# A change to a kernel

A Trainium2 kernel in raw Bass. Each change is traced through the code before it is run; then its result is given, and at the end why.

## The inputs

The reference program's inputs, by name, type and shape:

~~~text
L0_attn_x: float32 [8, 1024, 256]
L0_attn_Wg: float32 [4, 256, 256]
L0_attn_bg: float32 [4, 256]
L0_attn_Wv: float32 [4, 256, 256]
L0_attn_bv: float32 [4, 256]
L0_attn_Wd: float32 [4, 256, 256]
L0_attn_bd: float32 [4, 256]
L0_attn_gate_W: float32 [256, 4]
L0_ffn_ln_g: float32 [256]
L0_ffn_ln_b: float32 [256]
L0_ffn_bn_g: float32 [256]
L0_ffn_bn_b: float32 [256]
L0_ffn_bn_mean: float32 [256]
L0_ffn_bn_var: float32 [256]
L0_ffn_Wr: float32 [256, 8]
L0_ffn_br: float32 [8]
L0_ffn_W_down: float32 [8, 256, 64]
L0_ffn_b_down: float32 [8, 64]
L0_ffn_W_up: float32 [8, 64, 256]
L0_ffn_b_up: float32 [8, 256]
~~~

## The kernel

This version passes the check below. Parts that the changes do not touch are left out, as marked.

~~~python
from collections import namedtuple
from contextlib import ExitStack
import concourse.bass as bass
from concourse import mybir
ALU = mybir.AluOpType
ACT = mybir.ActivationFunctionType
AX = mybir.AxisListType
F32 = mybir.dt.float32
F16 = mybir.dt.float16
I32 = mybir.dt.int32
P = 128
EPS = 1e-5
X_SCALE = 2.0 ** 11
W_SCALE = 2.0 ** 8
H_SCALE = 2.0 ** 6
Q_W = 1 / (X_SCALE * W_SCALE)
GATE, DECAY, VALUE = range(3)
KINDS = (GATE, DECAY, VALUE)
STEPS = 24
BANKS = 3
CHUNK = 512
Batch = namedtuple("Batch", "n par")
def mixer_kernel(nc, x, Wg, bg, Wv, bv, Wd, bd, gate_W, ln_g, ln_b, bn_g, bn_b, bn_mean, bn_var,
                 Wr, br, W_down, b_down, W_up, b_up, out):
    B, S, D = x.shape
    M = Wg.shape[0]
    E, _, H = W_down.shape
    KT = D // P
    T = S // P
    C = S // CHUNK
    PLANES = M * KT
    EVAC = PLANES * 3 * C
    ADDS = PLANES - KT
    assert KT == 2 and T == 8 and C == 2 and M == 4 and 2 * H == P and PLANES * 3 == STEPS
    assert EVAC % BANKS == 0 and B % 2 == 0
    BIAS = {GATE: 0, VALUE: PLANES, DECAY: 2 * PLANES}
    LN_G, LN_B, BN_G, BN_B, BN_MEAN, BN_VAR = (3 * PLANES + KT * j for j in range(6))
    B_DOWN = BN_VAR + KT
    VECS = B_DOWN + E
    UP1 = KT * 2 * P
    UP2 = UP1 + D
    HB = UP2 + D
    EXPERT = HB + 2
    x_t = x.rearrange("b (t p) d -> b p t d", p=P)
    out_t = out.rearrange("b (t p) d -> b p t d", p=P)
    comb_dram = nc.dram_tensor("comb_dram", [2, M * S], F32, kind="Internal").ap()
    with ExitStack() as ctx:
        def sb(name, shape, dt=F32):
            return ctx.enter_context(nc.sbuf_tensor(name, shape, dt))
        def sem(name):
            return ctx.enter_context(nc.semaphore(name))
# ... lines 52 to 64 left out
        ones = sb("ones", [P, P])
        neg_half = sb("neg_half", [P, T])
# ... lines 67 to 70 left out
        small = sb("small", [P, 8, KT])
        x_in = sb("x_in", [P, 2, T, D])
        resid = sb("resid", [P, T, D])
        normed = sb("normed", [P, T, D])
# ... lines 75 to 92 left out
        moments = {k: sb("moments_" + k, [P, 5, T]) for k in "xaty"}
        root_in = {k: sb("root_in_" + k, [P, T]) for k in "xaty"}
        root = {k: sb("root_" + k, [P, T]) for k in "xaty"}
        mul_by = {k: sb("mul_by_" + k, [P, T]) for k in "xty"}
        add_to = {k: sb("add_to_" + k, [P, T]) for k in "xty"}
        shift_a = sb("shift_a", [P, T])
        logit = sb("logit", [P, T, M])
        beats = sb("beats", [P, 6, T])
# ... lines 101 to 105 left out
        share = sb("share", [P, T, M])
        comb = sb("comb", [P, M, T])
        comb_rows = sb("comb_rows", [M * T, P])
        u_sums = sb("u_sums", [P, KT, C])
# ... lines 110 to 114 left out
        ps_main = ctx.enter_context(nc.psum_tensor("ps_main", [P, BANKS, CHUNK], F32))
        ps_aux = ctx.enter_context(nc.psum_tensor("ps_aux", [P, 4, CHUNK], F32))
        ps_misc = ctx.enter_context(nc.psum_tensor("ps_misc", [P, CHUNK], F32))
# ... lines 118 to 126 left out
        rows_zero, pool_consts = sem("rows_zero"), sem("pool_consts")
# ... lines 128 to 130 left out
        bn_root_in, bn_root, prep_link = sem("bn_root_in"), sem("bn_root"), sem("prep_link")
# ... lines 132 to 138 left out
        summed = sem("summed")
        x_loaded = sem("x_loaded")
        x_link = sem("x_link")
        x_root_in, x_root, x_scale = sem("x_root_in"), sem("x_root"), sem("x_scale")
        x_normed, x_turned = sem("x_normed"), sem("x_turned")
        xh_ready, xl_ready = sem("xh_ready"), sem("xl_ready")
        gates_done, mix_link, margin_ready = sem("gates_done"), sem("mix_link"), sem("margin_ready")
        share_ready, comb_ready, comb_turned = sem("share_ready"), sem("comb_ready"), sem("comb_turned")
        comb_copied, comb_saved = sem("comb_copied"), sem("comb_saved")
        comb_loaded = [sem(f"comb_loaded{m}") for m in range(M)]
        a_turned, a_link, a_root_in, a_root = sem("a_turned"), sem("a_link"), sem("a_root_in"), sem("a_root")
        t_free, t_ready, t_link = sem("t_free"), sem("t_ready"), sem("t_link")
        t_root_in, t_root, u_scale, u_ready, u_turned = (
            sem("t_root_in"), sem("t_root"), sem("u_scale"), sem("u_ready"), sem("u_turned"))
        uh_ready, ul_ready = sem("uh_ready"), sem("ul_ready")
        route_link, z_ready, route_done = sem("route_link"), sem("z_ready"), sem("route_done")
        delta_ready, sig_ready, index_ready = sem("delta_ready"), sem("sig_ready"), sem("index_ready")
# ... lines 156 to 160 left out
        MIX_LINKS, ROUTE_LINKS, STAT_LINKS, Y_LINKS = 11, 12, 4, 7
        def iterations(eng, run):
            def turn(j, r):
                return Batch(2 * j + r, r % 2)
            run(turn(0, 0), turn(0, 1), None)
            with eng.Fori(0, B // 2 - 1) as j:
                for r in (1, 2):
                    run(turn(j, r), turn(j, r + 1), turn(j, r - 1))
            run(turn(0, B - 1), None, turn(0, B - 2))
            run(None, None, turn(0, B - 1))
        def chunk(c):
            return slice(c * CHUNK, (c + 1) * CHUNK)
        def tile(t):
            return slice(t * P, (t + 1) * P)
# ... lines 175 to 259 left out
        def _(pool):
            pool.memset(ident[:], 0.0).then_inc(ident_zero, 1)
            pool.wait_ge(ident_zero, 1)
            pool.affine_select(out=ident[:], in_=ident[:], compare_op=ALU.not_equal, fill=1.0, base=0,
                               pattern=[[-1, P]], channel_multiplier=1).then_inc(ident_ready, 1)
            pool.memset(neg_half[:], -0.5).then_inc(pool_consts, 1)
            pool.memset(ones[:], 1.0).then_inc(pool_consts, 1)
            for m in range(M):
                pool.memset(rank_init[:, :, m], float(M - 1 - m)).then_inc(pool_consts, 1)
            for e in range(E):
                pool.memset(order8[:, e:e + 1], float(E - e)).then_inc(pool_consts, 1)
            def power(key, ready, done, n):
                pool.wait_ge(ready, n + 1)
                pool.tensor_tensor(root[key][:], root_in[key][:], neg_half[:], ALU.pow).then_inc(done, 1)
            pool.wait_ge(pool_consts, 2 + M + E)
            power("x", x_root_in, x_root, 0)
            pool.wait_ge(bn_root_in, 1)
            pool.tensor_tensor(small[:, 1], small[:, 0], neg_half[:, 0:KT], ALU.pow).then_inc(bn_root, 1)
            def multiply(bt, p):
                pool.wait_ge(main_read, EVAC * bt.n + 6 * p + 6)
                pool.tensor_tensor(value_s[:, p % 2], gate_s[:, p % 2], value_s[:, p % 2], ALU.mult
                                   ).then_inc(input_ready, 1)
            def add(bt, p):
                pool.wait_ge(weighed, PLANES * bt.n + p + 1)
                if p >= 2 * KT:
                    pool.wait_ge(summed, ADDS * bt.n + p - 2 * KT + 1)
                a = acc[:, bt.par, p % KT]
                pool.tensor_tensor(a, a, hid[:, p % 4], ALU.add).then_inc(summed, 1)
            def run(bt, nx, pv):
                for s in range(STEPS):
                    p, k = divmod(s, 3)
                    if k == 0:
                        if p >= 2 + KT and bt:
                            add(bt, p - 2)
                        if p < 2 and pv:
                            add(pv, PLANES - 2 + p)
                    if k == 2 and bt:
                        multiply(bt, p)
                    if s == 7 and pv:
                        power("a", a_root_in, a_root, pv.n)
                    if s == 10 and pv:
                        power("t", t_root_in, t_root, pv.n)
                    if s == 13 and nx:
                        power("x", x_root_in, x_root, nx.n)
                    if s == 22 and pv:
                        power("y", y_root_in, y_root, pv.n)
            iterations(pool, run)
        @block.scalar
        def _(act):
            def mixer_high(m):
                act.wait_ge(w_loaded[m], 48)
                act.activation(w_hi[:, 3 * m:3 * m + 3], w_stage[:, m % 2], ACT.Copy, scale=W_SCALE
                               ).then_inc(w_hi_ready, 1)
            def normalise_x(nx, first):
                act.wait_ge(x_scale, 2 * nx.n + 2)
                for t in range(T):
                    ins = act.activation(normed[:, t], x_in[:, nx.par, t], ACT.Identity,
                                         bias=add_to["x"][:, t:t + 1], scale=mul_by["x"][:, t:t + 1])
                ins.then_inc(x_normed, 1)
            def high_x(nx):
                act.wait_ge(x_turned, nx.n + 1)
                for k in range(KT):
                    for c in range(C):
                        act.activation(xh[:, nx.par, k, chunk(c)], ps_aux[:, C * k + c], ACT.Copy
                                       ).then_inc(xh_ready, 1)
            def shares(nx):
                act.wait_ge(margin_ready, nx.n + 1)
                act.activation(share[:], margin[:], ACT.Sigmoid).then_inc(share_ready, 1)
            def evacuate(bt, p, kind, first):
                m, half = divmod(p, KT)
                col = BIAS[kind] + KT * m + half
                if kind == GATE and not (first and p < 2):
                    act.wait_ge(input_ready, PLANES * bt.n + p - 1)
                if kind == DECAY and not (first and p < 2):
                    act.wait_ge(scanned, PLANES * bt.n + p - 1)
                buf = {GATE: gate_s, DECAY: decay_s, VALUE: value_s}[kind]
                for c in range(C):
                    n = 6 * p + 2 * kind + c
                    act.wait_ge(main_filled, EVAC * bt.n + n + 1)
                    act.activation(buf[:, p % 2, chunk(c)], ps_main[:, n % BANKS],
                                   ACT.Tanh if kind == VALUE else ACT.Sigmoid,
                                   bias=vecs[:, col:col + 1], scale=Q_W).then_inc(main_read, 1)
                if kind == VALUE:
                    act.wait_ge(main_read, EVAC * bt.n + 6 * p + 4)
                    act.activation(decay_s[:, p % 2], decay_s[:, p % 2], ACT.Copy, bias=0.001, scale=0.998
                                   ).then_inc(decay_ready, 1)
            def normalise_t(pv):
                act.wait_ge(u_scale, 2 * pv.n + 2)
                for t in range(T):
                    ins = act.activation(normed[:, t], resid[:, t], ACT.Identity,
                                         bias=add_to["t"][:, t:t + 1], scale=mul_by["t"][:, t:t + 1])
                ins.then_inc(u_ready, 1)
            def high_u(pv):
                act.wait_ge(u_turned, pv.n + 1)
                for k in range(KT):
                    for c in range(C):
                        act.activation(uh[:, k, chunk(c)], ps_aux[:, C * k + c], ACT.Copy,
                                       accum_out=u_sums[:, k, c:c + 1]).then_inc(uh_ready, 1)
            def router_sigmoids(pv):
                act.wait_ge(delta_ready, pv.n + 1)
                act.activation(r8[:, 1], r8[:, 0], ACT.Sigmoid)
                act.activation(r8[:, 2], r8[:, 0], ACT.Sigmoid, scale=-1.0).then_inc(sig_ready, 1)
            def hidden(pv):
                act.wait_ge(down_done, pv.n + 1)
                for c in range(C):
                    act.activation(h32[:, chunk(c)], ps_aux[:, c], ACT.Relu,
                                   bias=expert[:, HB:HB + 2].bitcast(F32), scale=Q_W * H_SCALE
                                   ).then_inc(h_ready, 1)
                for c in range(C):
                    act.wait_ge(h_ready, C * pv.n + c + 1)
                    act.activation(up_in1[:, chunk(c)], h32[:, chunk(c)], ACT.Copy).then_inc(hh_ready, 1)
            mixer_high(0)
            act.wait_ge(gw_loaded, 16)
            act.activation(gw_hi[:], gw_stage[:], ACT.Copy, scale=W_SCALE).then_inc(w_hi_ready, 1)
            first = Batch(0, 0)
            normalise_x(first, True)
            high_x(first)
            mixer_high(1)
            shares(first)
            act.wait_ge(vecs_ready, 1)
            def run(bt, nx, pv):
                for s in range(STEPS):
                    p, kind = divmod(s, 3)
                    if bt:
                        evacuate(bt, p, kind, pv is None)
                    if not pv and s in (2, 8):
                        mixer_high(2 + (s == 8))
                    if pv:
                        if s == 11:
                            normalise_t(pv)
                        if s == 13:
                            high_u(pv)
                        if s == 16:
                            router_sigmoids(pv)
                        if s == 19:
                            hidden(pv)
                    if nx:
                        if s == 14:
                            if pv:
                                act.wait_ge(u_turned, pv.n + 1)
                            else:
                                act.wait_ge(x_turned, 1)
                            normalise_x(nx, False)
                        if s == 16:
                            high_x(nx)
                        if s == 18:
                            shares(nx)
            iterations(act, run)
        @block.vector
        def _(dve):
            def linker(sem_, base):
                count = [0]
                def link(ins):
                    count[0] += 1
                    ins.then_inc(sem_, 1)
                    dve.wait_ge(sem_, base + count[0])
                link.count = count
                return link
            def moments_of(key, rows, link):
                for t in range(T):
                    ins = dve.bn_stats(out=stats[key][:, t], in_=rows(t))
                link(ins)
                even, odd = stats[key][:, :, 0:3], stats[key][:, :, 3:6]
                mom = moments[key]
                dve.tensor_tensor(mom[:, 0], even[:, :, 1], odd[:, :, 1], ALU.add)
                dve.tensor_tensor(mom[:, 1], even[:, :, 2], odd[:, :, 2], ALU.add)
                link(dve.tensor_tensor(mom[:, 2], even[:, :, 1], odd[:, :, 1], ALU.subtract))
                link(dve.tensor_tensor(mom[:, 3], mom[:, 2], mom[:, 2], ALU.mult))
                link(dve.scalar_tensor_tensor(mom[:, 4], mom[:, 3], D / 4, mom[:, 1], ALU.mult, ALU.add))
            def mixer_low(m):
                dve.wait_ge(w_hi_ready, m + 1 + (m > 0))
                dve.scalar_tensor_tensor(w_lo[:, 3 * m:3 * m + 3].rearrange("p a k e -> p (a k e)"),
                                         w_stage[:, m % 2].rearrange("p a k e -> p (a k e)"), W_SCALE,
                                         w_hi[:, 3 * m:3 * m + 3].rearrange("p a k e -> p (a k e)"),
                                         ALU.mult, ALU.subtract).then_inc(w_lo_ready, 1)
            def x_moments(nx):
                dve.wait_ge(x_loaded, 16 * nx.n + 16)
                link = linker(x_link, STAT_LINKS * nx.n)
                moments_of("x", lambda t: x_in[:, nx.par, t], link)
                assert link.count[0] == STAT_LINKS
                dve.tensor_scalar(root_in["x"][:], moments["x"][:, 4], 1 / D, EPS, ALU.mult, ALU.add
                                  ).then_inc(x_root_in, 1)
            def scales(key, root_ready, n, done):
                dve.wait_ge(root_ready, n + 1)
                dve.tensor_scalar(mul_by[key][:], root[key][:], X_SCALE, None, ALU.mult).then_inc(done, 1)
                dve.wait_ge(done, 2 * n + 1)
                dve.scalar_tensor_tensor(add_to[key][:], moments[key][:, 0], -0.5, mul_by[key][:],
                                         ALU.mult, ALU.mult).then_inc(done, 1)
            def low_x(nx):
                for k in range(KT):
                    for c in range(C):
                        dve.wait_ge(xh_ready, KT * C * nx.n + C * k + c + 1)
                        dve.tensor_tensor(xl[:, nx.par, k, chunk(c)], ps_aux[:, C * k + c],
                                          xh[:, nx.par, k, chunk(c)], ALU.subtract).then_inc(xl_ready, 1)
            def rank_mixers(nx):
                link = linker(mix_link, MIX_LINKS * nx.n)
                dve.wait_ge(gates_done, nx.n + 1)
# ... lines 457 to 479 left out
            def weights_of(nx):
                dve.wait_ge(share_ready, nx.n + 1)
                dve.tensor_tensor(comb[:].rearrange("p m t -> p t m"), share[:], chosen[:], ALU.mult
                                  ).then_inc(comb_ready, 1)
            def copy_weights(nx, first):
                dve.wait_ge(comb_turned, nx.n + 1)
                if not first:
                    dve.wait_ge(comb_saved, 16 * nx.n)
                dve.tensor_copy(comb_rows[:], ps_comb).then_inc(comb_copied, 1)
            def scan(bt, p, first):
                dve.wait_ge(decay_ready, PLANES * bt.n + p + 1)
                dve.wait_ge(input_ready, PLANES * bt.n + p + 1)
                if p >= 2 * KT + 2:
                    dve.wait_ge(summed, ADDS * bt.n + p - 5)
                elif p < 4 and not first:
                    dve.wait_ge(summed, ADDS * bt.n + p - 3)
                dve.tensor_tensor_scan(hid[:, p % 4], decay_s[:, p % 2], value_s[:, p % 2], 0.0,
                                       ALU.mult, ALU.add).then_inc(scanned, 1)
            def weigh(bt, p):
                m, half = divmod(p, KT)
                dve.wait_ge(scanned, PLANES * bt.n + p + 1)
                if half == 0:
                    dve.wait_ge(comb_loaded[m], 16 * bt.n + 16)
                dst = acc[:, bt.par, half] if m == 0 else hid[:, p % 4]
                dve.tensor_tensor(dst, hid[:, p % 4], comb_all[:, m], ALU.mult).then_inc(weighed, 1)
            def a_moments(pv):
                dve.wait_ge(a_turned, pv.n + 1)
                link = linker(a_link, STAT_LINKS * pv.n)
                moments_of("a", lambda t: ps_tok[:, t], link)
                dve.tensor_scalar(root_in["a"][:], moments["a"][:, 4], 1 / D, EPS, ALU.mult, ALU.add
                                  ).then_inc(a_root_in, 1)
            def residual(pv):
                dve.wait_ge(a_root, pv.n + 1)
                dve.wait_ge(t_free, pv.n + 1)
                link = linker(t_link, STAT_LINKS * pv.n)
                dve.scalar_tensor_tensor(shift_a[:], moments["a"][:, 0], 0.5, root["a"][:], ALU.mult, ALU.mult)
                for t in range(T):
                    ins = dve.scalar_tensor_tensor(resid[:, t], ps_tok[:, t], root["a"][:, t:t + 1],
                                                   x_in[:, pv.par, t], ALU.mult, ALU.add)
                ins.then_inc(t_ready, 1)
                dve.wait_ge(t_ready, pv.n + 1)
                moments_of("t", lambda t: resid[:, t], link)
                dve.tensor_scalar(root_in["t"][:], moments["t"][:, 4], (1.0 + EPS) / D, EPS * EPS, ALU.mult, ALU.add
                                  ).then_inc(t_root_in, 1)
            def low_u(pv):
                for k in range(KT):
                    for c in range(C):
                        dve.wait_ge(uh_ready, KT * C * pv.n + C * k + c + 1)
                        dve.tensor_tensor(ul[:, k, chunk(c)], ps_aux[:, C * k + c], uh[:, k, chunk(c)],
                                          ALU.subtract).then_inc(ul_ready, 1)
            def route_in(pv):
                link = linker(route_link, ROUTE_LINKS * pv.n)
                link(dve.tensor_tensor(z_mean[:, 0], u_sums[:, :, 0], u_sums[:, :, 1], ALU.add))
                link(dve.tensor_tensor(z_mean[:, 1], z_mean[:, 0], route_mul[:], ALU.mult))
                link(dve.tensor_tensor(z_mean[:, 2], z_mean[:, 1], route_add[:], ALU.add))
                for k in range(KT):
                    ins = dve.tensor_scalar(z_all[:, k], ones[:], z_mean[:, 2, k:k + 1], None, ALU.mult)
                ins.then_inc(z_ready, 1)
            def route_logits(pv):
                link = linker(route_link, ROUTE_LINKS * pv.n + 3)
                dve.wait_ge(route_done, pv.n + 1)
                link(dve.tensor_tensor(r8[:, 3], ps_route, br_all[:], ALU.add))
                link(dve.tensor_reduce(r1[:, 0:1], r8[:, 3], AX.X, ALU.max))
                dve.tensor_scalar(r8[:, 0], r8[:, 3], r1[:, 0:1], None, ALU.subtract).then_inc(delta_ready, 1)
            def route_pick(pv):
                link = linker(route_link, ROUTE_LINKS * pv.n + 5)
                dve.wait_ge(sig_ready, pv.n + 1)
# ... lines 547 to 558 left out
            def low_h(pv):
                dve.wait_ge(hh_ready, C * pv.n + C)
                dve.tensor_copy(up_in2[0:H, :], up_in1[0:H, :])
                dve.tensor_tensor(up_in1[H:P, :], h32[H:P, :], up_in1[H:P, :], ALU.subtract
                                  ).then_inc(up_in_ready, 1)
            def y_moments(pv):
                link = linker(y_link, Y_LINKS * pv.n)
                dve.wait_ge(up_done, pv.n + 1)
                dve.scalar_tensor_tensor(r1[:, 6:7], r1[:, 5:6], 1 / D, r1[:, 5:6], ALU.mult, ALU.mult)
                moments_of("y", lambda t: ps_tok[:, t], link)
                dve.tensor_scalar(root_in["y"][:], moments["y"][:, 4], r1[:, 6:7], EPS, ALU.mult, ALU.add
                                  ).then_inc(y_root_in, 1)
            def finish(pv):
                link = linker(y_link, Y_LINKS * pv.n + STAT_LINKS)
                dve.wait_ge(y_root, pv.n + 1)
                link(dve.tensor_scalar(mul_by["y"][:], root["y"][:], r1[:, 5:6], None, ALU.mult))
                dve.scalar_tensor_tensor(add_to["y"][:], moments["y"][:, 0], 0.5, mul_by["y"][:], ALU.mult, ALU.mult)
                for t in range(T):
                    ins = dve.scalar_tensor_tensor(resid[:, t], ps_tok[:, t], mul_by["y"][:, t:t + 1],
                                                   resid[:, t], ALU.mult, ALU.add)
                link(ins)
                link(dve.tensor_tensor(add_to["y"][:], add_to["y"][:], shift_a[:], ALU.add))
                for t in range(T):
                    ins = dve.tensor_scalar(resid[:, t], resid[:, t], add_to["y"][:, t:t + 1], None, ALU.subtract)
                ins.then_inc(out_ready, 1)
            first = Batch(0, 0)
            dve.memset(up_in2[H:P, :], 0.0)
            dve.memset(experts[H:P, :, UP2:HB], 0.0).then_inc(rows_zero, 1)
            dve.wait_ge(rows_zero, 1)
            for row in (64, 96):
                dve.memset(up_in2[row:row + 1, :], H_SCALE).then_inc(consts, 1)
            x_moments(first)
            scales("x", x_root, 0, x_scale)
            mixer_low(0)
            dve.wait_ge(w_hi_ready, 2)
            dve.scalar_tensor_tensor(gw_lo[:], gw_stage[:], W_SCALE, gw_hi[:], ALU.mult, ALU.subtract
                                     ).then_inc(consts, 1)
            dve.wait_ge(vecs_turned, 1)
            dve.tensor_copy(vecs[:], ps_vecs).then_inc(vecs_ready, 1)
            low_x(first)
            dve.wait_ge(pool_consts, 2 + M + E)
            rank_mixers(first)
            mixer_low(1)
            weights_of(first)
            copy_weights(first, True)
            def prepare_router():
                link = linker(prep_link, 0)
                dve.wait_ge(vecs_ready, 1)
                v = {k: vecs[:, c:c + KT] for k, c in (("g", LN_G), ("b", LN_B), ("bg", BN_G), ("bb", BN_B),
                                                       ("mean", BN_MEAN), ("var", BN_VAR))}
                dve.tensor_scalar(small[:, 0], v["var"], EPS, None, ALU.add).then_inc(bn_root_in, 1)
                dve.wait_ge(bn_root, 1)
                link(dve.tensor_tensor(small[:, 2], small[:, 1], v["bg"], ALU.mult))
                link(dve.tensor_tensor(small[:, 3], v["b"], v["mean"], ALU.subtract))
                link(dve.tensor_tensor(small[:, 4], small[:, 3], small[:, 2], ALU.mult))
                link(dve.tensor_tensor(route_add[:], small[:, 4], v["bb"], ALU.add))
                link(dve.scalar_tensor_tensor(route_mul[:], small[:, 2], 1 / (X_SCALE * S), v["g"], ALU.mult, ALU.mult))
                return link
            def prepare_experts(link):
# ... lines 618 to 640 left out
                dve.tensor_scalar(experts[:, :, HB:HB + 2].bitcast(F32).rearrange("p e a -> p (e a)"), r8[:, 0],
                                  H_SCALE, None, ALU.mult).then_inc(experts_ready, 1)
            def run(bt, nx, pv):
                for s in range(STEPS):
                    p, k = divmod(s, 3)
                    at = (bt, p - 1) if p >= 1 else (pv, PLANES - 1)
                    if at[0] and k == 1:
                        scan(*at, pv is None)
                    if at[0] and k == 2:
                        weigh(*at)
                    if not pv:
                        if s == 2:
                            mixer_low(2)
                        if s == 3:
                            prep = prepare_router()
                        if s == 8:
                            mixer_low(3)
                        if s == 9:
                            prepare_experts(prep)
                    if pv:
                        if s == 5:
                            a_moments(pv)
                        if s == 8:
                            residual(pv)
                        if s == 11:
                            scales("t", t_root, pv.n, u_scale)
                        if s == 13:
                            low_u(pv)
                        if s == 14:
                            route_in(pv)
                        if s == 16:
                            route_logits(pv)
                            route_pick(pv)
                        if s == 19:
                            low_h(pv)
                        if s == 21:
                            y_moments(pv)
                        if s == 23:
                            finish(pv)
                    if nx:
                        if s == 12:
                            x_moments(nx)
                        if s == 14:
                            scales("x", x_root, nx.n, x_scale)
                        if s == 16:
                            low_x(nx)
                        if s == 18:
                            rank_mixers(nx)
                        if s == 19:
                            weights_of(nx)
                        if s == 20:
                            copy_weights(nx, False)
            iterations(dve, run)
        @block.tensor
        def _(pe):
            def turn_rows(rows_of, done):
                for k in range(KT):
                    for t in range(T):
                        ins = pe.transpose(ps_aux[:, C * k + t // 4, tile(t % 4)],
                                           normed[:, t, k * P:(k + 1) * P], ident[:])
                ins.then_inc(done, 1)
            def turn_x(nx):
                pe.wait_ge(x_normed, nx.n + 1)
                turn_rows(normed, x_turned)
            def gates(nx):
                pe.wait_ge(xh_ready, KT * C * (nx.n + 1))
                pe.wait_ge(xl_ready, KT * C * (nx.n + 1))
                for t in range(T):
                    n = 0
                    for k in range(KT):
                        for a, b in ((xh, gw_hi), (xh, gw_lo), (xl, gw_hi)):
                            ins = pe.matmul(ps_gates[:, M * t:M * (t + 1)], a[:, nx.par, k, tile(t)], b[:, k],
                                            start=(n == 0), stop=(n == 3 * KT - 1))
                            n += 1
                ins.then_inc(gates_done, 1)
            def turn_weights(nx):
                pe.wait_ge(comb_ready, nx.n + 1)
                pe.transpose(ps_comb, comb[:].rearrange("p m t -> p (m t)"), ident[:]).then_inc(comb_turned, 1)
# ... lines 719 to 737 left out
            def turn_a(pv):
                pe.wait_ge(summed, ADDS * pv.n + ADDS)
                for t in range(T):
                    for k in range(KT):
                        ins = pe.transpose(ps_tok[:, t, k * P:(k + 1) * P], acc[:, pv.par, k, tile(t)], ident[:])
                ins.then_inc(a_turned, 1)
            def turn_u(pv):
                pe.wait_ge(u_ready, pv.n + 1)
                turn_rows(normed, u_turned)
            def route(pv):
                pe.wait_ge(z_ready, pv.n + 1)
                for k in range(KT):
                    ins = pe.matmul(ps_route, z_all[:, k], wr[:, k], start=(k == 0), stop=(k == KT - 1))
                ins.then_inc(route_done, 1)
            def down(pv):
                pe.wait_ge(expert_loaded, 16 * pv.n + 16)
                pe.wait_ge(ul_ready, KT * C * (pv.n + 1))
                for c in range(C):
                    i = 0
                    for k in range(KT):
                        for part, v in ((0, uh), (1, uh), (0, ul)):
                            ins = pe.matmul(ps_aux[:, c], expert[:, (2 * k + part) * P:(2 * k + part + 1) * P],
                                            v[:, k, chunk(c)], start=(i == 0), stop=(i == 3 * KT - 1))
                            i += 1
                ins.then_inc(down_done, 1)
            def up(pv):
                pe.wait_ge(up_in_ready, pv.n + 1)
                for t in range(T):
                    pe.matmul(ps_tok[:, t], up_in1[:, tile(t)], expert[:, UP1:UP2], start=True, stop=False)
                    ins = pe.matmul(ps_tok[:, t], up_in2[:, tile(t)], expert[:, UP2:HB], start=False, stop=True)
                ins.then_inc(up_done, 1)
# ... lines 769 to 772 left out
            turn_x(first)
            pe.wait_ge(vecs_ready, 1)
            pe.wait_ge(consts, 3)
            gates(first)
            turn_weights(first)
            def hidden_bias():
                pe.wait_ge(experts_loaded, 16 * 8)
                pe.wait_ge(misc_loaded, 32)
                pe.wait_ge(comb_copied, 1)
                for e in range(E):
                    for k in range(KT):
                        ins = pe.matmul(ps_bias[:, e:e + 1], down_stage[:, e, k], vecs[:, LN_B + k:LN_B + k + 1],
                                        start=(k == 0), stop=(k == KT - 1))
                ins.then_inc(bias_turned, 1)
            def run(bt, nx, pv):
                for s in range(STEPS):
                    p, kind = divmod(s, 3)
                    if not pv and s == 6:
                        hidden_bias()
                    if pv:
                        if s == 5:
                            turn_a(pv)
                        if s == 12:
                            turn_u(pv)
                        if s == 15:
                            route(pv)
                        if s == 18:
                            down(pv)
                        if s == 21:
                            up(pv)
                    if nx:
                        if s == 15:
                            if pv:
                                pe.wait_ge(ul_ready, KT * C * (pv.n + 1))
                            turn_x(nx)
                        if s == 17:
                            gates(nx)
                        if s == 20:
                            turn_weights(nx)
                    if bt:
                        product(bt, p, kind, pv is None)
            iterations(pe, run)
_INS = ["L0_attn_x", "L0_attn_Wg", "L0_attn_bg", "L0_attn_Wv", "L0_attn_bv", "L0_attn_Wd", "L0_attn_bd",
# ... lines 816 to 818 left out
def kernel(**inputs):
# ... lines 820 to 824 left out
    for name in _INS:
        a = np.ascontiguousarray(inputs[name])
        arrays[f"in_{name}"] = a
        args.append(nc.dram_tensor(f"in_{name}", a.shape, mybir.dt.from_np(a.dtype), kind="ExternalInput").ap())
    shape = inputs["L0_attn_x"].shape
    args.append(nc.dram_tensor("out", shape, F32, kind="ExternalOutput").ap())
# ... lines 831 to 834 left out
~~~

## The check

Each version is built for the chip and then run in the instruction-level simulator with its race detector on. The run must end, and the outputs must be finite and agree with the reference within bounds. A version can fail by a data race, a semaphore race, a deadlock, NaN or inf, wrong values, a read of memory that it has not written, or a refusal by the build. The simulator fills memory that was never written with NaN and refuses most reads of bytes that still belong to an earlier tile.

## Change 1, to the kernel above

~~~diff
--- before.py
+++ after.py
@@ -94,7 +94,8 @@
         root_in = {k: sb("root_in_" + k, [P, T]) for k in "xaty"}
         root = {k: sb("root_" + k, [P, T]) for k in "xaty"}
         mul_by = {k: sb("mul_by_" + k, [P, T]) for k in "xty"}
-        add_to = {k: sb("add_to_" + k, [P, T]) for k in "xty"}
+        mean = {k: sb("mean_" + k, [P, T]) for k in "xt"}
+        add_y = sb("add_y", [P, T])
         shift_a = sb("shift_a", [P, T])
         logit = sb("logit", [P, T, M])
         beats = sb("beats", [P, 6, T])
@@ -139,7 +140,7 @@
         summed = sem("summed")
         x_loaded = sem("x_loaded")
         x_link = sem("x_link")
-        x_root_in, x_root, x_scale = sem("x_root_in"), sem("x_root"), sem("x_scale")
+        x_root_in, x_root, x_scaled = sem("x_root_in"), sem("x_root"), sem("x_scaled")
         x_normed, x_turned = sem("x_normed"), sem("x_turned")
         xh_ready, xl_ready = sem("xh_ready"), sem("xl_ready")
         gates_done, mix_link, margin_ready = sem("gates_done"), sem("mix_link"), sem("margin_ready")
@@ -148,8 +149,8 @@
         comb_loaded = [sem(f"comb_loaded{m}") for m in range(M)]
         a_turned, a_link, a_root_in, a_root = sem("a_turned"), sem("a_link"), sem("a_root_in"), sem("a_root")
         t_free, t_ready, t_link = sem("t_free"), sem("t_ready"), sem("t_link")
-        t_root_in, t_root, u_scale, u_ready, u_turned = (
-            sem("t_root_in"), sem("t_root"), sem("u_scale"), sem("u_ready"), sem("u_turned"))
+        t_root_in, t_root, t_scaled, u_ready, u_turned = (
+            sem("t_root_in"), sem("t_root"), sem("t_scaled"), sem("u_ready"), sem("u_turned"))
         uh_ready, ul_ready = sem("uh_ready"), sem("ul_ready")
         route_link, z_ready, route_done = sem("route_link"), sem("z_ready"), sem("route_done")
         delta_ready, sig_ready, index_ready = sem("delta_ready"), sem("sig_ready"), sem("index_ready")
@@ -273,8 +274,9 @@
                 pool.tensor_tensor(root[key][:], root_in[key][:], neg_half[:], ALU.pow).then_inc(done, 1)
             pool.wait_ge(pool_consts, 2 + M + E)
             power("x", x_root_in, x_root, 0)
-            pool.wait_ge(bn_root_in, 1)
-            pool.tensor_tensor(small[:, 1], small[:, 0], neg_half[:, 0:KT], ALU.pow).then_inc(bn_root, 1)
+            def bn_power():
+                pool.wait_ge(bn_root_in, 1)
+                pool.tensor_tensor(small[:, 1], small[:, 0], neg_half[:, 0:KT], ALU.pow).then_inc(bn_root, 1)
             def multiply(bt, p):
                 pool.wait_ge(main_read, EVAC * bt.n + 6 * p + 6)
                 pool.tensor_tensor(value_s[:, p % 2], gate_s[:, p % 2], value_s[:, p % 2], ALU.mult
@@ -286,23 +288,25 @@
                 a = acc[:, bt.par, p % KT]
                 pool.tensor_tensor(a, a, hid[:, p % 4], ALU.add).then_inc(summed, 1)
             def run(bt, nx, pv):
-                for s in range(STEPS):
-                    p, k = divmod(s, 3)
-                    if k == 0:
-                        if p >= 2 + KT and bt:
-                            add(bt, p - 2)
-                        if p < 2 and pv:
-                            add(pv, PLANES - 2 + p)
-                    if k == 2 and bt:
+                if pv:
+                    add(pv, PLANES - 1)
+                for p in range(PLANES):
+                    if p == 1 and pv:
+                        power("a", a_root_in, a_root, pv.n)
+                    if p == 1 and not pv:
+                        bn_power()
+                    if p == 2 and pv:
+                        power("t", t_root_in, t_root, pv.n)
+                    if p == 3 and nx:
+                        power("x", x_root_in, x_root, nx.n)
+                    if p == 7 and bt:
+                        add(bt, 6)
+                    if bt:
                         multiply(bt, p)
-                    if s == 7 and pv:
-                        power("a", a_root_in, a_root, pv.n)
-                    if s == 10 and pv:
-                        power("t", t_root_in, t_root, pv.n)
-                    if s == 13 and nx:
-                        power("x", x_root_in, x_root, nx.n)
-                    if s == 22 and pv:
+                    if p == 6 and pv:
                         power("y", y_root_in, y_root, pv.n)
+                    if p in (3, 4, 5, 6) and bt:
+                        add(bt, p - 1)
             iterations(pool, run)
         @block.scalar
         def _(act):
@@ -310,12 +314,6 @@
                 act.wait_ge(w_loaded[m], 48)
                 act.activation(w_hi[:, 3 * m:3 * m + 3], w_stage[:, m % 2], ACT.Copy, scale=W_SCALE
                                ).then_inc(w_hi_ready, 1)
-            def normalise_x(nx, first):
-                act.wait_ge(x_scale, 2 * nx.n + 2)
-                for t in range(T):
-                    ins = act.activation(normed[:, t], x_in[:, nx.par, t], ACT.Identity,
-                                         bias=add_to["x"][:, t:t + 1], scale=mul_by["x"][:, t:t + 1])
-                ins.then_inc(x_normed, 1)
             def high_x(nx):
                 act.wait_ge(x_turned, nx.n + 1)
                 for k in range(KT):
@@ -343,12 +341,6 @@
                     act.wait_ge(main_read, EVAC * bt.n + 6 * p + 4)
                     act.activation(decay_s[:, p % 2], decay_s[:, p % 2], ACT.Copy, bias=0.001, scale=0.998
                                    ).then_inc(decay_ready, 1)
-            def normalise_t(pv):
-                act.wait_ge(u_scale, 2 * pv.n + 2)
-                for t in range(T):
-                    ins = act.activation(normed[:, t], resid[:, t], ACT.Identity,
-                                         bias=add_to["t"][:, t:t + 1], scale=mul_by["t"][:, t:t + 1])
-                ins.then_inc(u_ready, 1)
             def high_u(pv):
                 act.wait_ge(u_turned, pv.n + 1)
                 for k in range(KT):
@@ -368,42 +360,35 @@
                 for c in range(C):
                     act.wait_ge(h_ready, C * pv.n + c + 1)
                     act.activation(up_in1[:, chunk(c)], h32[:, chunk(c)], ACT.Copy).then_inc(hh_ready, 1)
+            act.wait_ge(pool_consts, 2 + M + E)
+            act.activation(share[:, 0, 0:1], ones[:, 0:1], ACT.Sigmoid)
             mixer_high(0)
             act.wait_ge(gw_loaded, 16)
             act.activation(gw_hi[:], gw_stage[:], ACT.Copy, scale=W_SCALE).then_inc(w_hi_ready, 1)
-            first = Batch(0, 0)
-            normalise_x(first, True)
-            high_x(first)
+            high_x(Batch(0, 0))
             mixer_high(1)
-            shares(first)
             act.wait_ge(vecs_ready, 1)
             def run(bt, nx, pv):
                 for s in range(STEPS):
                     p, kind = divmod(s, 3)
+                    if pv:
+                        if s == 11:
+                            high_u(pv)
+                        if s == 14:
+                            router_sigmoids(pv)
+                        if s == 18:
+                            hidden(pv)
+                    elif s == 2:
+                        shares(bt)
+                    elif s in (4, 8):
+                        mixer_high(2 + (s == 8))
+                    if nx:
+                        if s == 15:
+                            high_x(nx)
+                        if s == 19:
+                            shares(nx)
                     if bt:
                         evacuate(bt, p, kind, pv is None)
-                    if not pv and s in (2, 8):
-                        mixer_high(2 + (s == 8))
-                    if pv:
-                        if s == 11:
-                            normalise_t(pv)
-                        if s == 13:
-                            high_u(pv)
-                        if s == 16:
-                            router_sigmoids(pv)
-                        if s == 19:
-                            hidden(pv)
-                    if nx:
-                        if s == 14:
-                            if pv:
-                                act.wait_ge(u_turned, pv.n + 1)
-                            else:
-                                act.wait_ge(x_turned, 1)
-                            normalise_x(nx, False)
-                        if s == 16:
-                            high_x(nx)
-                        if s == 18:
-                            shares(nx)
             iterations(act, run)
         @block.vector
         def _(dve):
@@ -439,12 +424,15 @@
                 assert link.count[0] == STAT_LINKS
                 dve.tensor_scalar(root_in["x"][:], moments["x"][:, 4], 1 / D, EPS, ALU.mult, ALU.add
                                   ).then_inc(x_root_in, 1)
-            def scales(key, root_ready, n, done):
-                dve.wait_ge(root_ready, n + 1)
-                dve.tensor_scalar(mul_by[key][:], root[key][:], X_SCALE, None, ALU.mult).then_inc(done, 1)
-                dve.wait_ge(done, 2 * n + 1)
-                dve.scalar_tensor_tensor(add_to[key][:], moments[key][:, 0], -0.5, mul_by[key][:],
-                                         ALU.mult, ALU.mult).then_inc(done, 1)
+            def normalise(key, rows, root_ready, scaled, b, done):
+                dve.wait_ge(root_ready, b.n + 1)
+                dve.tensor_scalar(mul_by[key][:], root[key][:], X_SCALE, None, ALU.mult)
+                dve.tensor_scalar(mean[key][:], moments[key][:, 0], 0.5, None, ALU.mult).then_inc(scaled, 1)
+                dve.wait_ge(scaled, b.n + 1)
+                for t in range(T):
+                    ins = dve.tensor_scalar(normed[:, t], rows[:, t], mean[key][:, t:t + 1],
+                                            mul_by[key][:, t:t + 1], ALU.subtract, ALU.mult)
+                ins.then_inc(done, 1)
             def low_x(nx):
                 for k in range(KT):
                     for c in range(C):
@@ -511,12 +499,13 @@
             def residual(pv):
                 dve.wait_ge(a_root, pv.n + 1)
                 dve.wait_ge(t_free, pv.n + 1)
-                link = linker(t_link, STAT_LINKS * pv.n)
                 dve.scalar_tensor_tensor(shift_a[:], moments["a"][:, 0], 0.5, root["a"][:], ALU.mult, ALU.mult)
                 for t in range(T):
                     ins = dve.scalar_tensor_tensor(resid[:, t], ps_tok[:, t], root["a"][:, t:t + 1],
                                                    x_in[:, pv.par, t], ALU.mult, ALU.add)
                 ins.then_inc(t_ready, 1)
+            def t_moments(pv):
+                link = linker(t_link, STAT_LINKS * pv.n)
                 dve.wait_ge(t_ready, pv.n + 1)
                 moments_of("t", lambda t: resid[:, t], link)
                 dve.tensor_scalar(root_in["t"][:], moments["t"][:, 4], (1.0 + EPS) / D, EPS * EPS, ALU.mult, ALU.add
@@ -529,6 +518,7 @@
                                           ALU.subtract).then_inc(ul_ready, 1)
             def route_in(pv):
                 link = linker(route_link, ROUTE_LINKS * pv.n)
+                dve.wait_ge(uh_ready, KT * C * (pv.n + 1))
                 link(dve.tensor_tensor(z_mean[:, 0], u_sums[:, :, 0], u_sums[:, :, 1], ALU.add))
                 link(dve.tensor_tensor(z_mean[:, 1], z_mean[:, 0], route_mul[:], ALU.mult))
                 link(dve.tensor_tensor(z_mean[:, 2], z_mean[:, 1], route_add[:], ALU.add))
@@ -572,14 +562,14 @@
                 link = linker(y_link, Y_LINKS * pv.n + STAT_LINKS)
                 dve.wait_ge(y_root, pv.n + 1)
                 link(dve.tensor_scalar(mul_by["y"][:], root["y"][:], r1[:, 5:6], None, ALU.mult))
-                dve.scalar_tensor_tensor(add_to["y"][:], moments["y"][:, 0], 0.5, mul_by["y"][:], ALU.mult, ALU.mult)
+                dve.scalar_tensor_tensor(add_y[:], moments["y"][:, 0], 0.5, mul_by["y"][:], ALU.mult, ALU.mult)
                 for t in range(T):
                     ins = dve.scalar_tensor_tensor(resid[:, t], ps_tok[:, t], mul_by["y"][:, t:t + 1],
                                                    resid[:, t], ALU.mult, ALU.add)
                 link(ins)
-                link(dve.tensor_tensor(add_to["y"][:], add_to["y"][:], shift_a[:], ALU.add))
+                link(dve.tensor_tensor(add_y[:], add_y[:], shift_a[:], ALU.add))
                 for t in range(T):
-                    ins = dve.tensor_scalar(resid[:, t], resid[:, t], add_to["y"][:, t:t + 1], None, ALU.subtract)
+                    ins = dve.tensor_scalar(resid[:, t], resid[:, t], add_y[:, t:t + 1], None, ALU.subtract)
                 ins.then_inc(out_ready, 1)
             first = Batch(0, 0)
             dve.memset(up_in2[H:P, :], 0.0)
@@ -588,8 +578,8 @@
             for row in (64, 96):
                 dve.memset(up_in2[row:row + 1, :], H_SCALE).then_inc(consts, 1)
             x_moments(first)
-            scales("x", x_root, 0, x_scale)
             mixer_low(0)
+            normalise("x", x_in[:, 0], x_root, x_scaled, first, x_normed)
             dve.wait_ge(w_hi_ready, 2)
             dve.scalar_tensor_tensor(gw_lo[:], gw_stage[:], W_SCALE, gw_hi[:], ALU.mult, ALU.subtract
                                      ).then_inc(consts, 1)
@@ -597,10 +587,6 @@
             dve.tensor_copy(vecs[:], ps_vecs).then_inc(vecs_ready, 1)
             low_x(first)
             dve.wait_ge(pool_consts, 2 + M + E)
-            rank_mixers(first)
-            mixer_low(1)
-            weights_of(first)
-            copy_weights(first, True)
             def prepare_router():
                 link = linker(prep_link, 0)
                 dve.wait_ge(vecs_ready, 1)
@@ -641,55 +627,65 @@
                 dve.tensor_scalar(experts[:, :, HB:HB + 2].bitcast(F32).rearrange("p e a -> p (e a)"), r8[:, 0],
                                   H_SCALE, None, ALU.mult).then_inc(experts_ready, 1)
             def run(bt, nx, pv):
-                for s in range(STEPS):
-                    p, k = divmod(s, 3)
-                    at = (bt, p - 1) if p >= 1 else (pv, PLANES - 1)
-                    if at[0] and k == 1:
-                        scan(*at, pv is None)
-                    if at[0] and k == 2:
-                        weigh(*at)
-                    if not pv:
-                        if s == 2:
-                            mixer_low(2)
-                        if s == 3:
-                            prep = prepare_router()
-                        if s == 8:
-                            mixer_low(3)
-                        if s == 9:
-                            prepare_experts(prep)
+                def plane(b, p):
+                    if b:
+                        scan(b, p, pv is None)
+                        weigh(b, p)
+                if pv:
+                    plane(pv, PLANES - 1)
+                    a_moments(pv)
+                else:
+                    mixer_low(1)
+                    rank_mixers(bt)
+                    weights_of(bt)
+                    copy_weights(bt, True)
+                    mixer_low(2)
+                    prep = prepare_router()
+                plane(bt, 0)
+                if pv:
+                    residual(pv)
+                    t_moments(pv)
+                else:
+                    mixer_low(3)
+                plane(bt, 1)
+                if pv:
+                    normalise("t", resid, t_root, t_scaled, pv, u_ready)
+                else:
+                    prepare_experts(prep)
+                plane(bt, 2)
+                if nx:
+                    x_moments(nx)
+                if pv:
+                    route_in(pv)
+                    low_u(pv)
+                if nx:
                     if pv:
-                        if s == 5:
-                            a_moments(pv)
-                        if s == 8:
-                            residual(pv)
-                        if s == 11:
-                            scales("t", t_root, pv.n, u_scale)
-                        if s == 13:
-                            low_u(pv)
-                        if s == 14:
-                            route_in(pv)
-                        if s == 16:
-                            route_logits(pv)
-                            route_pick(pv)
-                        if s == 19:
-                            low_h(pv)
-                        if s == 21:
-                            y_moments(pv)
-                        if s == 23:
-                            finish(pv)
-                    if nx:
-                        if s == 12:
-                            x_moments(nx)
-                        if s == 14:
-                            scales("x", x_root, nx.n, x_scale)
-                        if s == 16:
-                            low_x(nx)
-                        if s == 18:
-                            rank_mixers(nx)
-                        if s == 19:
-                            weights_of(nx)
-                        if s == 20:
-                            copy_weights(nx, False)
+                        dve.wait_ge(u_turned, pv.n + 1)
+                    else:
+                        dve.wait_ge(x_turned, 1)
+                    normalise("x", x_in[:, nx.par], x_root, x_scaled, nx, x_normed)
+                if pv:
+                    route_logits(pv)
+                plane(bt, 3)
+                if pv:
+                    route_pick(pv)
+                if nx:
+                    low_x(nx)
+                plane(bt, 4)
+                if nx:
+                    rank_mixers(nx)
+                if pv:
+                    low_h(pv)
+                plane(bt, 5)
+                if nx:
+                    weights_of(nx)
+                if pv:
+                    y_moments(pv)
+                if nx:
+                    copy_weights(nx, False)
+                plane(bt, 6)
+                if pv:
+                    finish(pv)
             iterations(dve, run)
         @block.tensor
         def _(pe):
@@ -773,8 +769,6 @@
             turn_x(first)
             pe.wait_ge(vecs_ready, 1)
             pe.wait_ge(consts, 3)
-            gates(first)
-            turn_weights(first)
             def hidden_bias():
                 pe.wait_ge(experts_loaded, 16 * 8)
                 pe.wait_ge(misc_loaded, 32)
@@ -787,28 +781,31 @@
             def run(bt, nx, pv):
                 for s in range(STEPS):
                     p, kind = divmod(s, 3)
-                    if not pv and s == 6:
-                        hidden_bias()
-                    if pv:
-                        if s == 5:
-                            turn_a(pv)
-                        if s == 12:
-                            turn_u(pv)
-                        if s == 15:
-                            route(pv)
-                        if s == 18:
-                            down(pv)
-                        if s == 21:
-                            up(pv)
-                    if nx:
-                        if s == 15:
-                            if pv:
-                                pe.wait_ge(ul_ready, KT * C * (pv.n + 1))
-                            turn_x(nx)
-                        if s == 17:
-                            gates(nx)
-                        if s == 20:
-                            turn_weights(nx)
+                    if not pv:
+                        if s == 1:
+                            gates(bt)
+                        if s == 4:
+                            turn_weights(bt)
+                        if s == 6:
+                            hidden_bias()
+                    if pv and s == 4:
+                        turn_a(pv)
+                    if pv and s == 11:
+                        turn_u(pv)
+                    if pv and s == 13:
+                        route(pv)
+                    if nx and s == 15:
+                        if pv:
+                            pe.wait_ge(ul_ready, KT * C * (pv.n + 1))
+                        turn_x(nx)
+                    if nx and s == 17:
+                        gates(nx)
+                    if pv and s == 17:
+                        down(pv)
+                    if pv and s == 20:
+                        up(pv)
+                    if nx and s == 21:
+                        turn_weights(nx)
                     if bt:
                         product(bt, p, kind, pv is None)
             iterations(pe, run)
~~~

### Trace

1. Hunks in order.
- `add_to` is replaced by `mean` (x, t) and `add_y`; `x_scale`/`u_scale` become `x_scaled`/`t_scaled`.
- Pool: the BN power moves to p=1 of the first run. Adds and powers are re-slotted.
- Act: `normalise_x`/`normalise_t` leave. A warm-up Sigmoid writes `share[:, 0, 0:1]`. First `shares` moves to s=2, `mixer_high(2)` to s=4. Other calls now precede `evacuate`.
- DVE: `normalise` replaces `scales` and writes `normed`. `t_moments` is split off `residual`; `route_in` gains a `uh_ready` wait. `run` is ordered by planes, and first-batch ranking enters it.
- PE: first `gates` moves to s=1 and first `turn_weights` to s=4. Turns other than `turn_x`, route, down and up shift by a slot or two.

2. Values of `normalise`. It computes (row - 0.5*mom0) * (root*X_SCALE); the old form was row*mul - 0.5*mom0*mul, the same algebra. Both pointer scalars are F32 `[P, 1]` in SBUF, so they share a dtype, as the Trainium skill's page on DVE scalar operands requires. `mul_by` carries no increment, but the later `mean` instruction on the same FIFO engine does, and `dve.wait_ge(scaled, b.n + 1)` follows. There is one increment per batch: 1 for batch 0, 2 for batch 1. The read-after-write is closed.

3. `normed` has two uses. Could `normalise("t", pv)` overwrite rows PE still turns for bt? DVE ran `low_x(bt)` in the previous run behind `xh_ready`, which act raises only after `x_turned`. Could `normalise("x", nx)` overwrite t rows? `dve.wait_ge(u_turned, pv.n + 1)`, or `x_turned` 1 in the first run, orders that.

4. Act's removed waits were on `x_scale`, `u_scale`, `u_turned`, `x_turned`. `high_x` and `high_u` still wait for their turns. `x_in` and `resid` are now read on DVE. The loader for a reused `x_in` slot is left out; the last reader of that slot remains `residual`, which raises `t_ready`.

5. Warm-up `share`: `ones` is written before `pool_consts` reaches 2+M+E. The later full write by `shares` waits for `margin_ready`; DVE raises that after waiting on `w_hi_ready`, which follows the warm-up on act. Ordered.

6. First run, by hand. PE s=0 product, s=1 `gates(bt)`. DVE `mixer_low(1)` needs `w_hi_ready` 3, raised by act's prologue. `rank_mixers` needs `gates_done`; act s=2 `shares`; DVE `weights_of`; PE s=4 turns; DVE copies. `mixer_low(2)` needs 4, from act s=4, whose earlier evacuations skip plane waits for p<2. `prepare_router` needs `bn_root`: pool p=1 after `multiply(0)`, `main_read` 6, act s=2. `plane(bt, 0)` raises `scanned` 1, so act passes the DECAY wait at s=7, and s=8 raises `w_hi_ready` 5 for `mixer_low(3)`. `hidden_bias` at PE s=6 waits for `comb_copied`. No cycle in the printed waits.

7. Middle run, batch n. Pool `add(pv, 7)` needs `plane(pv, 7)`, first on DVE. PE s=4 turns a, DVE takes moments, pool p=1 gives `a_root`. After `plane(bt, 0)` come residual and t moments; pool p=2 gives `t_root`. After `plane(bt, 1)` comes `normalise` t; PE s=11, act s=11 `high_u`. DVE `route_in` then has all four `uh_ready`, also covering `u_sums`. Pool p=3 gives `x_root` before `multiply(3)`. PE s=13 routes, act s=14 takes the sigmoids before evacuating VALUE of plane 4, and DVE needs only plane 3 next.

8. Later in that run: PE s=15 turns x, act s=15 copies, and act's DECAY wait at s=16, `scanned` 8n+4, is met by plane 3. PE s=17 does gates then down. Act s=18 hidden feeds `low_h`; act s=19 shares needs margins ranked before `low_h`. PE s=20 up, s=21 turns weights. Pool does `multiply(6)`, then `power("y")`, before `finish`. At p=7, `add(6)` needs plane 6, which precedes `finish`. The last run has only pv work and its chain has the same order.

9. Adds: 2,3,4,5 at p=3..6, 6 at p=7, 7 in the next run, six as `ADDS`. `scan(6)` waits for 6n+1, the add of plane 2. `scan(0)` of the next batch waits for 6(n+1)-3, the add of plane 4. The `hid` slots hold.

10. PSUM. `ps_main`, `ps_aux` and `ps_misc` fill eight banks, so `ps_tok` with T*D=2048 values fits only as a view; its definition is left out, and aliasing with `ps_aux` is assumed. `turn_a` follows `finish` through `weighed` and `summed`. `turn_x` waits for `ul_ready`. `down` follows `gates(nx)`, which waits for every `xh_ready` and `xl_ready`. `up` waits for `up_in_ready`. If the small results sit in `ps_misc`, `route_logits` precedes `low_x` and hence gates; `copy_weights` precedes the next `route_in`; `prepare_experts` precedes `low_x(nx)`. No pair is found unordered.

11. The first product. Formerly `gates(first)` waited for `xh_ready` and `xl_ready` 4 before any product. Now `product(bt, 0, GATE, True)` at s=0 precedes `gates(bt)`. The printed prologue waits are only `vecs_ready`, `consts` and, inside `turn_x(first)`, `x_normed`, and DVE raises all three before `low_x(first)`. Is `xl` ordered before its read? Only waits inside `product` could do it; its 19 lines are left out and unchanged. If it waits only for weights, this is a data race on `xl`. The printed lines settle neither case. Later batches are covered by `gates(nx)` at s=17.

12. Names: `add_y` replaces every printed `add_to["y"]`, and no printed line keeps `x_scale` or `u_scale`. The left-out DMA code would hardly use those, though that is unseen. Link counts stay: four in each `moments_of`, three more in `finish`.

13. Weighing. No printed line gives a fault, and the reordered chains run without a cycle. The riskiest new access is the first product's read of `xh`/`xl` before `gates(bt)`; no printed line closes it, and only an unseen wait in `product` could. With the verdict resting on printed faults, a pass is the more likely forecast, and a data race at that product the main alternative.

Verdict before the run: it passes the check (chance of passing: 64 in 100).

### Result

The version passed the check.

## Why change 1 passed

A near version failed with a data race:

~~~text
RaceCondition: Single-core race (core 0)
READ(u_sums) without proper synchronization with prior op WRITE(u_sums) which is Activation instruction #98, but this READ is only synchronized with Activation instructions through #93.
Prior Instruction I-871 : ACT Activation wait:S[u_turned]>=R[Activation_tmp_756] out=[dt.float16@u_split_set:[[4096, 128], [1, 512]], dt.float32@u_sums_set:[[4, 128], [1, 1]]] in=[dt.float32@ps_aux_set:[[2048, 128], [1, 512]], 0, 1, 0] func=ActivationFunctionType.Copy  update:S[uh_ready]++1
[cut]
~~~

From that version to this one:

~~~diff
--- before.py
+++ after.py
@@ -519,4 +519,5 @@
             def route_in(pv):
                 link = linker(route_link, ROUTE_LINKS * pv.n)
+                dve.wait_ge(uh_ready, KT * C * (pv.n + 1))
                 link(dve.tensor_tensor(z_mean[:, 0], u_sums[:, :, 0], u_sums[:, :, 1], ALU.add))
                 link(dve.tensor_tensor(z_mean[:, 1], z_mean[:, 0], route_mul[:], ALU.mult))
~~~

`route_in` reads `u_sums`, which `high_u` on Act fills through `accum_out`, one increment of `uh_ready` per piece, `KT * C` = 4 per batch. In the passing kernel `low_u(pv)` ran at s == 13 and `route_in(pv)` at s == 14; `low_u` waited for each of the four increments, so `route_in` inherited the order from its neighbour on the same engine. The change calls `route_in(pv)` before `low_u(pv)`, and that cover is gone. The added line `dve.wait_ge(uh_ready, KT * C * (pv.n + 1))` restores it: 4 for batch 0, 8 for batch 1, reached only when all four activations of that batch have completed.

The near version differs only by that line. Its message names a READ of `u_sums` against the write by Activation instruction #98, with synchronisation only through #93; the printed instruction has `func=ActivationFunctionType.Copy`, writes `u_sums_set` and updates `uh_ready`, so it is one of `high_u`'s. The reader is not printed; likely it is the first add of `route_in`.

The deciding rule comes from the code and the message: a cross-engine read needs a wait that covers the last write. The Trainium skill likewise says the engines synchronise only through semaphores. A chip run of either version is not run.

The trace in hindsight. The forecast was right. Step 7 decided it: "DVE `route_in` then has all four `uh_ready`, also covering `u_sums`". It did not say that the removed cover was `low_u`'s waits, and step 13 named another access as the riskiest. 

Step 11 rested on the left-out `product`. The simulator's pass makes it likely that a wait there orders the first read of `xl`; its lines remain unseen. Step 10 assumed how `ps_tok` and the small PSUM views are placed, step 4 left the `x_in` loader open, and step 12 guessed that the hidden DMA code does not use the old semaphore names. The build and the pass settle these for the checker, not for the chip.

To carry over. When a call is moved ahead of a neighbour on the same engine, list the waits the neighbour made and check that each buffer the moved call reads still has a wait that covers its last write, accumulator outputs such as `u_sums` included.
